# A change to a kernel

A Trainium2 kernel in raw Bass. Each change is traced through the code before it is run; then its result is given, and at the end why.

## The inputs

From the reference program:

~~~python
kernel_name = 'mk_flamingo_gated_d1_seqx_r8_9b323c'
~~~

The reference program's inputs, by name, type and shape:

~~~text
x: float32 [32, 64, 128]
ctx_1024: float32 [32, 64, 128]
mask_BxS2_bk0: bool [32, 64]
g_xattn: float32 [1]
g_ffn: float32 [1]
L0_xattn_g1: float32 [128]
L0_xattn_b1: float32 [128]
L0_xattn_g2: float32 [128]
L0_xattn_b2: float32 [128]
L0_xattn_Wq: float32 [128, 1024]
L0_xattn_Wkv: float32 [128, 2048]
L0_xattn_Wout: float32 [1024, 128]
L0_ffn_gate_w: float32 [8, 128]
L0_ffn_wi_gate: float32 [8, 512, 128]
L0_ffn_wi_up: float32 [8, 512, 128]
L0_ffn_wo: float32 [8, 128, 512]
~~~

## The kernel

This version passes the check below. Parts that the changes do not touch are left out, as marked.

~~~python
from contextlib import ExitStack
import concourse.bass as bass
from concourse import mybir
F32 = mybir.dt.float32
F32R = mybir.dt.float32r
BF16 = mybir.dt.bfloat16
U32 = mybir.dt.uint32
I32 = mybir.dt.int32
U8 = mybir.dt.uint8
ALU = mybir.AluOpType
ACT = mybir.ActivationFunctionType
AX_X = mybir.AxisListType.X
P = 128
B, S, D = 32, 64, 128
HEADS, DH = 16, 64
EPS = 1e-5
E, F = 8, 512
TOP_K = 2
N = B * S
CAP = max(int(N / E * 1.25), 1)
ROWS = TOP_K * CAP
SLOTS = E * ROWS
SCALE = 1.0 / float(DH) ** 0.5
MASKED = 1e30
GB = 4
NG = B // GB
HALVES = 2 * GB
PAIRS = 4
GT = GB * S
# ... lines 30 to 32 left out
FC = F // P
SC = ROWS // P
NT = N // P
HEADS_OF_SLOT = {2: (0, 3), 3: (3, 6), 4: (6, 9), 5: (9, 12), 6: (12, 14), 7: (14, 16)}
assert ROWS % P == 0 and CAP <= 512 and NG % 2 == 0
def flamingo_block(nc, x, ctx_in, mask, g_xattn, g_ffn, g1, b1, g2, b2, Wq, Wkv, Wout,
                   gate_w, wi_gate, wi_up, wo, out):
    with ExitStack() as ctx:
        def sb(name, shape, dt=F32, scope=ctx):
            return scope.enter_context(nc.sbuf_tensor(name, shape, dt))
        def bank(name):
            return ctx.enter_context(nc.psum_tensor(name, [P, 512], F32))
        def sem(name):
            return ctx.enter_context(nc.semaphore(name))
# ... lines 47 to 49 left out
        y_tokens = nc.dram_tensor("y_tokens", (TOP_K * N, D), F32).ap()
        x1_tokens = nc.dram_tensor("x1_tokens", (N, D), F32).ap()
        ident = sb("ident", [P, P])
        before = sb("before", [P, P], BF16)
# ... lines 54 to 67 left out
        A = sb("A", [P, 2, HEADS, D], F32R)
        Bw = sb("Bw", [P, 2, HEADS, D], F32R)
        tok = sb("tok", [P, 2, GB, D])
        X = sb("X", [P, 2, 2, GB, D], F32R)
        XT = sb("XT", [P, 2, 2, GB, P], F32R)
# ... lines 73 to 76 left out
        mask_u8 = sb("mask_u8", [1, 2, GT], U8)
        mask_g = sb("mask_g", [1, 2, GB, S], BF16)
# ... lines 79 to 109 left out
        wts_all = sb("wts_all", [P, NT, TOP_K])
        row_i = sb("row_i", [P, 2, SC], U32)
        with ExitStack() as first:
            wq_sb = sb("wq_sb", [P, HEADS * DH], F32, first)
            wkv_sb = sb("wkv_sb", [P, 2 * HEADS * DH], F32, first)
            wout_sb = sb("wout_sb", [P, HEADS // 2, D], F32, first)
            gate_sb = sb("gate_sb", [E, D], F32, first)
            w_t = sb("w_t", [P, 3 * HEADS // 2, P], F32, first)
            empty = sb("empty", [P, SC, ROW], F32, first)
        with ExitStack() as second:
# ... lines 120 to 133 stand in the diff
            part = sb("part", [P, NT, D], F32, fourth)
            final = sb("final", [P, NT, D], F32, fourth)
        sc_bank = [bank("sc0"), bank("sc1")]
        tr_bank = bank("tr")
        px_bank = bank("pxb")
        q_bank = [bank("q0"), bank("q1")]
        y_bank = bank("yb")
        r_bank = bank("rb")
        setup_banks = [sc_bank[0], sc_bank[1], tr_bank, px_bank, q_bank[0], q_bank[1]]
        in_qkv, in_wout, in_affine, in_small = sem("in_qkv"), sem("in_wout"), sem("in_affine"), sem("in_small")
        in_tok = [sem("in_tok0"), sem("in_tok1")]
        in_resid = [sem("in_resid0"), sem("in_resid1")]
        empty_ready, slots_empty = sem("empty_ready"), sem("slots_empty")
        const_step, consts = sem("const_step"), sem("consts")
        gate_copied, tanh_done = sem("gate_copied"), sem("tanh_done")
        wt_done, wt_copied = sem("wt_done"), sem("wt_copied")
        ab_done, ab_hi, ab_lo = sem("ab_done"), sem("ab_hi"), sem("ab_lo")
        gate_done = sem("gate_done")
        stats_step, rstd_step = sem("stats_step"), sem("rstd_step")
        normed_done, scaled_done, tok_done = sem("normed_done"), sem("scaled_done"), sem("tok_done")
        X_hi, X_lo = sem("X_hi"), sem("X_lo")
        xt_done, xt_hi, xt_lo = sem("xt_done"), sem("xt_hi"), sem("xt_lo")
        q_done, q_hi, q_lo = sem("q_done"), sem("q_hi"), sem("q_lo")
        mask_ready = sem("mask_ready")
        s_done, max_done, exp_done = sem("s_done"), sem("max_done"), sem("exp_done")
        recip_done, norm_done = sem("recip_done"), sem("norm_done")
        tr_done, tr_hi, tr_lo = sem("tr_done"), sem("tr_hi"), sem("tr_lo")
        px_done, px_hi, px_lo = sem("px_done"), sem("px_hi"), sem("px_lo")
        y_done, y_copied, yt_done = sem("y_done"), sem("y_copied"), sem("yt_done")
        x1_done, t_stats_step, t_rstd_step = sem("x1_done"), sem("t_stats_step"), sem("t_rstd_step")
        xn_done, xnt_done, xnt_copied = sem("xn_done"), sem("xnt_done"), sem("xnt_copied")
        logits_done, route_step, place_step = sem("logits_done"), sem("route_step"), sem("place_step")
        gap_done, ratio_done, wts_done = sem("gap_done"), sem("ratio_done"), sem("wts_done")
        onehot_done, pos_done, counts_step = sem("onehot_done"), sem("pos_done"), sem("counts_step")
        slot_done = sem("slot_done")
        x1_stored, in_x1, wts_kept = [sem("x1_stored0"), sem("x1_stored1")], sem("in_x1"), sem("wts_kept")
# ... lines 170 to 180 stand in the diff
        def apart(eng):
            eng.sem_inc(waits_met, 1)
        def schedule(eng, body):
            body(0, 0, False, False, True, True)
            body(1, 1, True, False, True, True)
            with eng.Fori(1, NG // 2 - 1) as it:
                body(it * 2, 0, True, True, True, True)
                body(it * 2 + 1, 1, True, True, True, True)
# ... lines 189 to 202 stand in the diff
        def _(sp):
            def load_tok(n, p):
                sp.dma_start(tok[0:S, p], ctx_in[n * GB:(n + 1) * GB].rearrange("b s d -> s b d")).then_inc(in_tok[p], 16)
                sp.dma_start(tok[S:P, p], x[n * GB:(n + 1) * GB].rearrange("b s d -> s b d")).then_inc(in_tok[p], 16)
                sp.dma_start(mask_u8[:, p], mask[n * GB:(n + 1) * GB].rearrange("b s -> (b s)").unsqueeze(0)
                             ).then_inc(in_tok[p], 16)
            def load_resid(n, p):
                sp.dma_start(x1[:, p], x_flat[n * GT:(n + 1) * GT, :].rearrange("(c p) d -> p c d", p=P)
                             ).then_inc(in_resid[p], 16)
            sp.dma_start(wq_sb[:], Wq).then_inc(in_qkv, 16)
            load_tok(0, 0)
            sp.dma_start(wkv_sb[:], Wkv).then_inc(in_qkv, 16)
            sp.dma_start(wout_sb[:], Wout.rearrange("(c p) e -> p c e", p=P)).then_inc(in_wout, 16)
# ... lines 216 to 218 left out
            sp.wait_ge(empty_ready, 2)
            for e in range(E):
                sp.dma_start(x_slots[e * ROWS:(e + 1) * ROWS, :].rearrange("(c p) d -> p c d", p=P),
                             empty[:]).then_inc(slots_empty, 16)
            for c in range(TOP_K * NT // 4):
                sp.dma_start(y_tokens[c * 512:(c + 1) * 512, :].rearrange("(c p) d -> p c d", p=P),
                             empty[:, 0:4, 0:D]).then_inc(slots_empty, 16)
# ... lines 226 to 231 stand in the diff
                sp.dma_start(x1_tokens[n * GT:(n + 1) * GT, :].rearrange("(c p) d -> p c d", p=P), x1[:, p]
                             ).then_inc(x1_stored[p], 16)
            for n in range(2, NG):
                p = n % 2
                store_x1(n - 2, p)
# ... lines 237 to 242 stand in the diff
                load_resid(n, p)
                sp.wait_ge(scattered[p], n // 2 * 16 * TC * TOP_K)
                sp.sem_inc(xn_free, 1)
            def load_expert(e, p):
                for j, w in enumerate((wi_gate, wi_up)):
                    sp.dma_start(ew[:, p, j], w[bass.ds(e, 1)].rearrange("o (c p) d -> p (o c) d", p=P)
                                 ).then_inc(in_ew[p], 16)
                sp.dma_start(ew[:, p, 2], wo[bass.ds(e, 1)].rearrange("o d (c f) -> d (o c) f", c=FC)
                             ).then_inc(in_ew[p], 16)
            def load_inputs(e, p):
                sp.dma_start(xe[:, p], x_slots[bass.ds(e * ROWS, ROWS), :].rearrange("(c p) d -> p c d", p=P)
                             ).then_inc(in_xe[p], 16)
            sp.wait_ge(s_done, LAST)
# ... lines 256 to 259 left out
            for p in range(2):
                sp.wait_ge(scattered[p], 16 * TOP_K * NT // 2)
            load_inputs(0, 0)
            load_inputs(1, 1)
            for p in range(2):
# ... lines 265 to 274 stand in the diff
                next_expert(it * 2 + 1, 1)
            sp.wait_ge(y_sent, 16 * SC * E)
            for r in range(4):
                for k in range(TOP_K):
                    row = k * N + r * 512
                    sp.dma_start(y_pick[:, k, 4 * r:4 * r + 4], y_tokens[row:row + 512, :].rearrange(
                        "(c p) d -> p c d", p=P)).then_inc(picked[r], 16)
            for r in range(4):
                sp.wait_ge(final_done, 4 * r + 4)
                sp.dma_start(out_flat[r * 512:(r + 1) * 512, :].rearrange("(c p) d -> p c d", p=P),
                             final[:, 4 * r:4 * r + 4]).then_inc(stored, 16)
            sp.wait_ge(stored, 64)
        @block.gpsimd
        def _(pool):
# ... lines 289 to 292 left out
            for s in (wts_kept, counts_step, y_copied):
                pool.sem_inc(s, 1)
            pool.sem_inc(xn_free, 2)
# ... lines 296 to 320 left out
            const(pool.affine_select(out=row_offset[:], in_=row_offset[:], compare_op=ALU.is_gt, fill=float(N),
                                     base=CAP, pattern=[[-P, SC]], channel_multiplier=-1))
# ... lines 323 to 326 left out
            pool.sem_inc(consts, 1)
            def ln_rstd(n):
                pool.wait_ge(stats_step, n * 2 * GB + 2 * GB)
                apart(pool)
                pool.tensor_scalar(var_adj[:], moments[:, :, 1], var_scale[:, 0:1], var_eps[:, 0:1],
# ... lines 332 to 362 stand in the diff
            def normalise(u, i):
                pool.wait_ge(recip_done, u + 1)
                pool.tensor_tensor(probs[:, i % 2], probs[:, i % 2],
                                   rsums[:, i % 2].unsqueeze(2).broadcast_to((P, PAIRS, P)), ALU.mult
                                   ).then_inc(norm_done, 1)
            def token_rstd(n):
                pool.wait_ge(t_stats_step, n * 2 * TC + 2 * TC)
                apart(pool)
# ... lines 371 to 373 left out
            def number_tokens(n, p):
                pool.wait_ge(xn_free, n + 1)
                apart(pool)
                pool.tensor_copy(xn[:, p, :, D], token_f[:, bass.ds(n * TC, TC)]).then_inc(xn_done, 1)
            def count_tokens(n):
# ... lines 379 to 385 left out
                pool.tensor_copy(wts_all[:, bass.ds(n * TC, TC), :], wts_g[:]).then_inc(wts_kept, 1)
            def scatter(n, p, k):
# ... lines 388 to 390 left out
                for c in range(TC):
                    i = TOP_K * c + k
                    pool.indirect_dma_start(x_slots, bass.IndirectOffsetOnAxis(slot[:, p, i:i + 1], 0),
                                            xn[:, p, c], None, bounds_check=SLOTS - 1, oob_is_err=False
                                            ).then_inc(scattered[p], 16)
            pool.wait_ge(slots_empty, 16 * (E + TOP_K * NT // 4))
            def group(g, p, y, tail, ln, more):
                for i in range(HALVES):
                    normalise(g * HALVES + i, i)
                    if tail and i == 0:
                        token_rstd(g - 2)
                        number_tokens(g - 2, p)
# ... lines 403 to 412 stand in the diff
                        scatter(g - 2, p, 0)
                    if tail and i == 7:
                        scatter(g - 2, p, 1)
            schedule(pool, group)
            for n in (NG - 2, NG - 1):
                token_rstd(n)
                number_tokens(n, n % 2)
# ... lines 420 to 441 stand in the diff
            act.dma_start(gains[:, 1:2], g_ffn.partition_broadcast(P)).then_inc(in_small, 16)
            act.dma_start(gate_sb[:], gate_w).then_inc(in_small, 16)
            act.wait_ge(in_small, 48)
            act.activation(tanhs[:], gains[:], ACT.Tanh).then_inc(tanh_done, 1)
            for k in range(6):
                act.wait_ge(wt_done, k + 1)
                act.copy(flat(w_t[:, 4 * k:4 * k + 4]), setup_banks[k][:]).then_inc(wt_copied, 1)
# ... lines 449 to 454 stand in the diff
                h0 = 8 * (k % 4 // 2) + k % 2
                dst = (A if k < 4 else Bw)[:, 0, h0:h0 + 7:2]
                act.activation(dst, setup_banks[k % 6][:].rearrange("p (h d) -> p h d", h=4), ACT.Copy,
                               scale=SCALE if k < 4 else 1.0).then_inc(ab_hi, 1)
            for k in range(8):
                ab_round(k)
            xt_round(1, 1, y_bank)
            def q_round(n, p, k):
                act.wait_ge(q_done, n * 8 + k + 1)
                act.copy(q[:, p, 0, :, 2 * k:2 * k + 2, :].rearrange("p b h s -> p h b s"),
                         q_bank[k % 2][:].rearrange("p (h b s) -> p h b s", h=2, b=GB)).then_inc(q_hi, 1)
# ... lines 466 to 476 left out
            def probs_round(v, i, early):
                act.wait_ge(tr_done, v + 1)
                if not early:
                    act.wait_ge(px_done, v - 1)
                act.copy(probs_t[:, i % 2, 0], tr_bank[:]).then_inc(tr_hi, 1)
            def px_round(v, p, i):
                b, hf = divmod(i, 2)
                act.wait_ge(px_done, v + 1)
                act.copy(flat(px[:, p, 0, b, 8 * hf:8 * hf + 8]), px_bank[:]).then_inc(px_hi, 1)
            def copy_y(n):
                act.wait_ge(y_done, n + 1)
                act.copy(flat(yt[:]), y_bank[:, 0:GT]).then_inc(y_copied, 1)
            def copy_xnt(n):
                act.wait_ge(xnt_done, n + 1)
                act.copy(flat(xn_t[:]), r_bank[:, 0:GT]).then_inc(xnt_copied, 1)
# ... lines 492 to 494 left out
            act.wait_ge(slots_empty, 16 * (E + TOP_K * NT // 4))
            def group(g, p, y, tail, ln, more):
                start = isinstance(g, int) and g == 0
                for i in range(HALVES):
                    u = g * HALVES + i
# ... lines 500 to 505 stand in the diff
                        probs_round(u - 1, (i - 1) % 2, start and i < 3)
                    if tail and i == 2:
                        copy_xnt(g - 2)
                    if tail and i == 4:
                        gate_ratio(g - 2)
                    if y and i == 7:
                        copy_y(g - 1)
                    if ln and i == 7:
                        xt_round(g + 2, p, r_bank)
            schedule(act, group)
# ... lines 516 to 552 stand in the diff
                for t, (a, b) in enumerate(((0, 0), (0, 1), (1, 0))):
                    mm = pe.matmul(o, w(a), v(b), start=start and t == 0, stop=stop and t == 2, **kw)
                return mm
            pe.wait_ge(consts, 1)
            pe.wait_ge(in_qkv, 32)
            for k in range(6):
                for j in range(4):
                    c = 4 * k + j
                    src = wq_sb[:, c * P:(c + 1) * P] if c < 8 else wkv_sb[:, (c - 8) * P:(c - 7) * P]
                    mm = pe.transpose(setup_banks[k][:, j * P:(j + 1) * P], src, ident[:])
                mm.then_inc(wt_done, 1)
            def transpose_tok(n, p, dst):
                pe.wait_ge(tok_done, n + 1)
                for b in range(GB):
                    mm = pe.transpose(dst[:, b * P:(b + 1) * P], tok[:, p, b], ident[:])
                mm.then_inc(xt_done, 1)
            transpose_tok(0, 0, r_bank)
            pe.wait_ge(in_small, 48)
            pe.transpose(y_bank[:, 0:E], gate_sb[:], ident[0:E, 0:E]).then_inc(gate_done, 1)
            pe.wait_ge(in_wout, 16)
            pe.wait_ge(wt_copied, 6)
            for k in range(8):
                if k >= 6:
                    pe.wait_ge(ab_lo, k - 5)
                for j in range(4):
# ... lines 578 to 583 left out
                    mm = pe.matmul(setup_banks[k % 6][:, j * P:(j + 1) * P], lhs, rhs, start=True, stop=True)
                mm.then_inc(ab_done, 1)
            def project(n, p, k, fresh=False):
                if not fresh:
                    pe.wait_ge(q_lo, n * 8 + k - 1)
                for h in (2 * k, 2 * k + 1):
                    mm = product(q_bank[k % 2][:, (h % 2) * GT:(h % 2 + 1) * GT], lambda a: A[:, a, h],
                                 lambda b: XT[:, p, b, :, S:P], GT)
                mm.then_inc(q_done, 1)
# ... lines 593 to 598 left out
            def scores(g, p, u, i, early):
                b, hf = divmod(i, 2)
                if i == 0:
                    pe.wait_ge(q_lo, g * 8 + 8)
                    pe.wait_ge(mask_ready, g + 1)
# ... lines 604 to 608 left out
                for j in range(PAIRS):
                    h = 2 * (PAIRS * hf + j)
                    mm = product(s[:, j], lambda a: flat(q[:, p, a, b, h:h + 2]), lambda c: XT[:, p, c, b], P,
                                 start=False, stop=j == PAIRS - 1, skip_group_check=True)
                mm.then_inc(s_done, 1)
            def transpose_probs(v, i, early):
                pe.wait_ge(norm_done, v + 1)
                if not early:
                    pe.wait_ge(tr_lo, v)
                for j in range(PAIRS):
                    mm = pe.transpose(tr_bank[:, j * P:(j + 1) * P], probs[:, i % 2, j], ident[:])
                mm.then_inc(tr_done, 1)
            def mix(v, p, i, early):
                pe.wait_ge(tr_lo, v + 1)
# ... lines 623 to 626 left out
                product(px_bank[:], lambda a: X[:, p, a, i // 2], lambda b: probs_t[:, i % 2, b], 512
                        ).then_inc(px_done, 1)
            mix_group = [0]
            def out_heads(n, p, h0, h1):
                if h0 == 0:
                    pe.wait_ge(px_lo, n * HALVES + HALVES)
                    pe.wait_ge(y_copied, n + 1)
                for h in range(h0, h1):
                    mm = product(y_bank[:, 0:GT], lambda a: Bw[:, a, h], lambda b: px[:, p, b, :, h], GT,
                                 start=h == 0, stop=h == HEADS - 1)
                if h1 == HEADS:
                    mm.then_inc(y_done, 1)
            def transpose_y(n):
                pe.wait_ge(y_copied, n + 2)
                for c in range(TC):
                    mm = pe.transpose(r_bank[:, c * P:(c + 1) * P], yt[:, c], ident[:])
                mm.then_inc(yt_done, 1)
            def transpose_xn(n, p):
                pe.wait_ge(xn_done, n * (TC + 1) + TC + 1)
                for c in range(TC):
                    mm = pe.transpose(r_bank[:, c * P:(c + 1) * P], xn[:, p, c, 0:D], ident[:])
                mm.then_inc(xnt_done, 1)
            def route_logits(n):
                pe.wait_ge(xnt_copied, n + 1)
                for c in range(TC):
                    mm = pe.matmul(r_bank[:, c * E:(c + 1) * E], xn_t[:, c], gate_t[:], start=True, stop=True)
                mm.then_inc(logits_done, 1)
            def positions(n):
                pe.wait_ge(onehot_done, n + 1)
                pe.wait_ge(counts_step, n * TC + 1)
                for c in range(TC):
# ... lines 658 to 662 left out
                    mm = pe.matmul(o, ones[:], counts[:], start=False, stop=True)
                mm.then_inc(pos_done, 1)
            def group(g, p, y, tail, ln, more):
                start = isinstance(g, int) and g == 0
                for i in range(HALVES):
# ... lines 668 to 690 left out
                    if not (start and i < 2):
                        mix(u - 2, p if i >= 2 else 1 - p, (i - 2) % HALVES, start and i == 2)
# ... lines 693 to 696 left out
            mix(LAST - 2, 1, HALVES - 2, False)
            transpose_probs(LAST - 1, 1, False)
            transpose_xn(NG - 2, 0)
            mix(LAST - 1, 1, HALVES - 1, False)
# ... lines 701 to 773 stand in the diff
                dve.wait_ge(in_tok[p], loads * 48)
                for b in range(GB):
                    dve.bn_stats(stats[:, b], tok[:, p, b]).then_inc(stats_step, 1)
                dve.wait_ge(stats_step, n * 2 * GB + GB)
                if not isinstance(n, int):
                    apart(dve)
                for b in range(GB):
                    dve.bn_aggr(moments[:, b], stats[:, b]).then_inc(stats_step, 1)
            def ln_normalise(n, p):
                dve.wait_ge(rstd_step, n * 2 + 2)
                for b in range(GB):
                    ins = dve.tensor_scalar(tok[:, p, b], tok[:, p, b], moments[:, b, 0:1], rstd[:, b:b + 1],
                                            ALU.subtract, ALU.mult)
                ins.then_inc(normed_done, 1)
            def rest(out_lo, full, hi, wait_for, value, done, scale=None):
                dve.wait_ge(wait_for, value)
                if scale is None:
                    dve.tensor_tensor(out_lo, full, hi.bitcast(F32), ALU.subtract).then_inc(done, 1)
                else:
                    dve.scalar_tensor_tensor(out_lo, full, scale, hi.bitcast(F32), ALU.mult, ALU.subtract
# ... lines 794 to 801 stand in the diff
            dve.tensor_copy(gate_t[:], y_bank[:, 0:E]).then_inc(gate_copied, 1)
            xt_rest(0, 0, r_bank)
            for k in range(8):
                dst = A if k < 4 else Bw
                h0 = 8 * (k % 4 // 2) + k % 2
                rest(dst[:, 1, h0:h0 + 7:2], setup_banks[k % 6][:].rearrange("p (h d) -> p h d", h=4),
                     dst[:, 0, h0:h0 + 7:2], ab_hi, k + 1, ab_lo, SCALE if k < 4 else None)
            xt_rest(1, 1, y_bank)
# ... lines 810 to 834 left out
            def residual(n, p, nh):
                dve.wait_ge(yt_done, n + 1)
                dve.wait_ge(in_resid[p], nh * 16 + 16)
                dve.scalar_tensor_tensor(flat(x1[:, p]), r_bank[:, 0:GT], tanhs[:, 0:1], flat(x1[:, p]),
                                         ALU.mult, ALU.add).then_inc(x1_done, 1)
# ... lines 840 to 846 left out
            def token_norm(n, p):
                dve.wait_ge(t_rstd_step, n * 2 + 2)
                dve.wait_ge(xn_free, n + 1)
                for c in range(TC):
                    dve.tensor_scalar(xn[:, p, c, 0:D], x1[:, p, c], t_moments[:, c, 0:1], t_rstd[:, c:c + 1],
                                      ALU.subtract, ALU.mult).then_inc(xn_done, 1)
            ROUTE = 6
            def route(n):
# ... lines 855 to 864 left out
                dve.tensor_tensor(gap[:], top[:, :, 1], top[:, :, 0], ALU.subtract).then_inc(gap_done, 1)
# ... lines 866 to 873 left out
            def place(n, p):
# ... lines 875 to 893 left out
                dve.tensor_scalar(wts_g[:], wts[:], tanhs[:, 1:2], None, ALU.mult).then_inc(wts_done, 1)
# ... lines 895 to 898 left out
            def group(g, p, y, tail, ln, more):
                start = isinstance(g, int) and g == 0
                gh = g // 2 if isinstance(g, int) else half[0]
                for i in range(HALVES):
# ... lines 903 to 906 left out
                    if not (start and i < 2):
                        px_rest(u - 2, p if i >= 2 else 1 - p, (i - 2) % HALVES)
                    if not (not more and i == 7):
                        row_max(u + 1, i + 1, start and i < 1)
                    if not (start and i < 1):
                        probs_rest(u - 1, i - 1)
                    if tail and i == 0:
                        residual(g - 2, p, gh - 1)
                    if tail and i == 1:
# ... lines 916 to 921 stand in the diff
                        ln_normalise(g + 2, p)
                    if tail and i == 6:
                        place(g - 2, p)
                    if ln and i == 7:
                        xt_rest(g + 2, p, r_bank)
# ... lines 927 to 929 left out
            with dve.Fori(1, NG // 2 - 1) as it:
                half[0] = it
                group(it * 2, 0, True, True, True, True)
                group(it * 2 + 1, 1, True, True, True, True)
            group(NG - 2, 0, True, True, False, True)
            group(NG - 1, 1, True, True, False, False)
            residual(NG - 2, 0, NG // 2 - 1)
            px_rest(LAST - 2, 1, HALVES - 2)
            probs_rest(LAST - 1, 1)
            token_norm(NG - 2, 0)
# ... lines 940 to 979 stand in the diff
                dve.wait_ge(picked[r], 16 * TOP_K)
                for c in range(4 * r, 4 * r + 4):
                    dve.scalar_tensor_tensor(part[:, c], y_pick[:, 0, c], wts_all[:, c, 0:1], x1_all[:, c],
                                             ALU.mult, ALU.add).then_inc(part_done, 1)
                dve.wait_ge(part_done, 4 * r + 4)
                for c in range(4 * r, 4 * r + 4):
                    dve.scalar_tensor_tensor(final[:, c], y_pick[:, 1, c], wts_all[:, c, 1:2], part[:, c],
                                             ALU.mult, ALU.add).then_inc(final_done, 1)
# ... lines 988 to 1006 left out
~~~

## The check

Each version is built for the chip and then run in the instruction-level simulator with its race detector on. The run must end, and the outputs must be finite and agree with the reference within bounds. A version can fail by a data race, a semaphore race, a deadlock, NaN or inf, wrong values, a read of memory that it has not written, or a refusal by the build. The simulator fills memory that was never written with NaN and refuses most reads of bytes that still belong to an earlier tile. The race detector takes semaphore waits and drains, with what follows from them, as order. Queue order serves between TensorE's matmuls and transposes, except in the row-tile case below; on another engine it does not order a compute instruction's write after an earlier compute instruction's read, whatever the distance. It also counts as data races, when nothing orders them, two engines on one PSUM bank and 32-partition quadrant, reads included; two matmuls from different row tiles of one tiling mode into one bank and quadrant; and two Pool instructions in which different Q7 cores both read or both write the same 16 partitions, the cores being counted from each operand's start partition. A wait on an engine's compute instruction covers its earlier compute instructions. Most reads of SBUF or PSUM bytes last written under another tensor's name are refused, padding included.

## Change 1, to the kernel above

~~~diff
--- before.py
+++ after.py
@@ -120,14 +120,15 @@
             px = sb("px", [P, 2, 2, GB, HEADS, S], F32R, second)
             q = sb("q", [P, 2, 2, GB, HEADS, S], F32R, second)
         with ExitStack() as third:
-            hid = sb("hid", [P, 2, 2, FC, ROWS], F32R, third)
-            hid_full = sb("hid_full", [P, 2, ROWS], F32, third)
+            hid = sb("hid", [P, TOP_K, 2, FC, CAP], F32R, third)
+            hid_full = sb("hid_full", [P, 4, CAP], F32, third)
+            yet = sb("yet", [P, ROWS], F32, third)
             ye = sb("ye", [P, 2, SC, D], F32, third)
             silu = sb("silu", [P, 2, CAP], F32, third)
             xe_t = sb("xe_t", [P, 2, 2, SC * P], F32R, third)
             xe = sb("xe", [P, 2, SC, ROW], F32, third)
+            ewt = sb("ewt", [P, 2, 3, 2, FC, P], F32R, third)
             ew = sb("ew", [P, 2, 3, FC, P], F32, third)
-            ewt = sb("ewt", [P, 2, 3, 2, FC, P], F32R, third)
             x1_all = sb("x1_all", [P, NT, D], F32, third)
         with ExitStack() as fourth:
             y_pick = sb("y_pick", [P, TOP_K, NT, D], F32, fourth)
@@ -170,11 +171,10 @@
         scattered, xn_free = [sem("scattered0"), sem("scattered1")], sem("xn_free")
         in_ew = [sem("in_ew0"), sem("in_ew1")]
         in_xe = [sem("in_xe0"), sem("in_xe1")]
-        ewt_done, ewt_hi, ewt_lo = sem("ewt_done"), sem("ewt_hi"), sem("ewt_lo")
-        xet_done, xet_hi, xet_lo, rows_done = sem("xet_done"), sem("xet_hi"), sem("xet_lo"), sem("rows_done")
+        turned, turned_hi, turned_lo, rows_done = sem("turned"), sem("turned_hi"), sem("turned_lo"), sem("rows_done")
         gu_done, silu_done, hid_done = sem("gu_done"), sem("silu_done"), sem("hid_done")
         hid_hi, hid_lo = sem("hid_hi"), sem("hid_lo")
-        ye_done, ye_copied, ye_free, y_sent = sem("ye_done"), sem("ye_copied"), sem("ye_free"), sem("y_sent")
+        yet_done, yet_copied, ye_done, ye_copied, ye_free, y_sent = sem("yet_done"), sem("yet_copied"), sem("ye_done"), sem("ye_copied"), sem("ye_free"), sem("y_sent")
         waits_met = sem("waits_met")
         picked = [sem(f"picked{r}") for r in range(4)]
         part_done, final_done, stored = sem("part_done"), sem("final_done"), sem("stored")
@@ -189,14 +189,27 @@
             body(NG - 2, 0, True, True, False, True)
             body(NG - 1, 1, True, True, False, False)
         def experts(eng, body):
-            body(0, 0, True, True)
-            with eng.Fori(0, E // 2 - 1) as it:
-                body(it * 2 + 1, 1, False, True)
-                body(it * 2 + 2, 0, False, True)
-            body(E - 1, 1, False, False)
+            body(0, 0, 1)
+            body(1, 1, 2)
+            with eng.Fori(1, E // 2 - 1) as it:
+                body(it * 2, 0, it + 1)
+                body(it * 2 + 1, 1, it + 2)
+            body(E - 2, 0, E // 2)
+            body(E - 1, 1, None)
+        TURNS = 5
+        TURN_AFTER = {1: 0, 3: 1, 4: 2, 5: 3, 6: 4}
+        UNITS = TOP_K * FC
         def flat(ap):
             names = "abcdef"[:ap.ndim - 1]
             return ap.rearrange(f"p {' '.join(names)} -> p ({' '.join(names)})")
+        def turned_into(part, p, j):
+            if j < 3:
+                return flat(ewt[:, p, j, part])
+            return xe_t[:, p, part, 0:512] if j == 3 else xe_t[:, p, part, 512:ROWS]
+        def turn_bank(e, j):
+            if isinstance(e, int) and e == 0:
+                return (sc_bank[0], sc_bank[1], q_bank[0], r_bank, tr_bank)[j]
+            return r_bank if j % 2 else tr_bank
         LAST = NG * HALVES
         block = ctx.enter_context(nc.Block())
         @block.sync
@@ -226,6 +239,7 @@
             for n in range(2, 5):
                 sp.wait_ge(xt_done, n - 1)
                 sp.wait_ge(X_lo, n - 1)
+                sp.wait_ge(mask_ready, n - 1)
                 load_tok(n, n % 2)
             def store_x1(n, p):
                 sp.wait_ge(x1_done, n + 1)
@@ -237,6 +251,7 @@
                 if n + 3 < NG:
                     sp.wait_ge(xt_done, n + 2)
                     sp.wait_ge(X_lo, n + 2)
+                    sp.wait_ge(mask_ready, n + 2)
                     load_tok(n + 3, 1 - p)
                 sp.wait_ge(x1_stored[p], n // 2 * 16)
                 sp.wait_ge(xn_done, (n - 1) * (TC + 1))
@@ -265,10 +280,9 @@
                 sp.wait_ge(x1_stored[p], NG // 2 * 16)
             sp.dma_start(x1_all[:], x1_tokens.rearrange("(c p) d -> p c d", p=P)).then_inc(in_x1, 16)
             def next_expert(e, p):
-                sp.wait_ge(ewt_done, e * 3 + 3)
+                sp.wait_ge(turned, e * TURNS + TURNS)
                 load_expert(e + 2, p)
                 sp.wait_ge(rows_done, e + 1)
-                sp.wait_ge(xet_done, e * 2 + 2)
                 load_inputs(e + 2, p)
             with sp.Fori(0, E // 2 - 1) as it:
                 next_expert(it * 2, 0)
@@ -332,31 +346,25 @@
                                    ALU.mult, ALU.add).then_inc(rstd_step, 1)
                 pool.wait_ge(rstd_step, n * 2 + 1)
                 pool.tensor_tensor(rstd[:], var_adj[:], minus_half[:], ALU.pow).then_inc(rstd_step, 1)
-            def ln_affine(n, p):
+            def ln_gain(n, p):
                 pool.wait_ge(normed_done, n + 1)
                 pool.tensor_tensor(tok[:, p], tok[:, p], affine[:, 0:1, :].broadcast_to((P, GB, D)),
                                    ALU.mult).then_inc(scaled_done, 1)
+            def ln_shift(n, p):
                 pool.wait_ge(scaled_done, n + 1)
                 pool.tensor_tensor(tok[:, p], tok[:, p], affine[:, 1:2, :].broadcast_to((P, GB, D)),
                                    ALU.add).then_inc(tok_done, 1)
-            def split_tok(n, p, fresh=False):
-                if not fresh:
-                    pool.wait_ge(px_done, (n - 1) * HALVES)
-                pool.wait_ge(tok_done, n + 1)
-                apart(pool)
-                pool.tensor_copy(X[:, p, 0], tok[:, p]).then_inc(X_hi, 1)
+            def split_tok(n, p):
                 pool.wait_ge(X_hi, n + 1)
                 pool.tensor_tensor(X[:, p, 1], tok[:, p], X[:, p, 0].bitcast(F32), ALU.subtract).then_inc(X_lo, 1)
-            def group_mask(n, p):
-                pool.tensor_scalar(mask_g[:, p].rearrange("a b s -> a (b s)"), mask_u8[:, p], MASKED, MASKED,
-                                   ALU.mult, ALU.subtract).then_inc(mask_ready, 1)
             ln_rstd(0)
             pool.wait_ge(in_affine, 4 * 16)
-            ln_affine(0, 0)
+            ln_gain(0, 0)
+            ln_shift(0, 0)
             ln_rstd(1)
-            ln_affine(1, 1)
-            group_mask(0, 0)
-            split_tok(0, 0, fresh=True)
+            ln_gain(1, 1)
+            ln_shift(1, 1)
+            split_tok(0, 0)
             pool.memset(empty[:], 0.0).then_inc(empty_ready, 1)
             pool.wait_ge(empty_ready, 1)
             pool.memset(empty[:, :, D:ROW], EMPTY).then_inc(empty_ready, 1)
@@ -403,10 +411,11 @@
                     if ln and i == 2:
                         ln_rstd(g + 2)
                     if more and i == 3:
-                        group_mask(g + 1, 1 - p)
-                        split_tok(g + 1, 1 - p, fresh=isinstance(g, int) and g == 0)
+                        split_tok(g + 1, 1 - p)
                     if ln and i == 4:
-                        ln_affine(g + 2, p)
+                        ln_gain(g + 2, p)
+                    if ln and i == 5:
+                        ln_shift(g + 2, p)
                     if tail and i == 5:
                         count_tokens(g - 2)
                     if tail and i == 6:
@@ -420,22 +429,36 @@
                 count_tokens(n)
                 scatter(n, n % 2, 0)
                 scatter(n, n % 2, 1)
-            def expert(e, p, first, more):
-                for f in range(FC):
-                    pool.wait_ge(hid_hi, e * FC + f + 1)
-                    pool.tensor_tensor(hid[:, p, 1, f], hid_full[:, f % 2], hid[:, p, 0, f].bitcast(F32),
-                                       ALU.subtract).then_inc(hid_lo, 1)
-                if not first:
-                    pool.wait_ge(y_sent, e * 16 * SC)
-                pool.sem_inc(ye_free, 1)
+            def hidden_rest(e, u):
+                k, f = divmod(u, FC)
+                pool.wait_ge(hid_hi, e * UNITS + u + 1)
+                pool.tensor_tensor(hid[:, k, 1, f], hid_full[:, u % 4], hid[:, k, 0, f].bitcast(F32),
+                                   ALU.subtract).then_inc(hid_lo, 1)
+            def send_rows(e, p, c):
+                pool.indirect_dma_start(y_tokens, bass.IndirectOffsetOnAxis(row_i[:, p, c:c + 1], 0),
+                                        ye[:, p, c], None, bounds_check=TOP_K * N - 1, oob_is_err=False
+                                        ).then_inc(y_sent, 16)
+            def rows_copied(e):
                 pool.wait_ge(rows_done, e + 1)
                 pool.wait_ge(ye_copied, e * 2 + 2)
                 apart(pool)
-                for c in range(SC):
-                    pool.indirect_dma_start(y_tokens, bass.IndirectOffsetOnAxis(row_i[:, p, c:c + 1], 0),
-                                            ye[:, p, c], None, bounds_check=TOP_K * N - 1, oob_is_err=False
-                                            ).then_inc(y_sent, 16)
+            def expert(e, p, number):
+                first = isinstance(e, int) and e == 0
+                if not first:
+                    if not (isinstance(e, int) and e == 1):
+                        pool.wait_ge(y_sent, (e - 1) * 16 * SC)
+                    pool.sem_inc(ye_free, 1)
+                for u in range(UNITS):
+                    hidden_rest(e, u)
+                    if not first and u == FC - 1:
+                        rows_copied(e - 1)
+                    if not first and u >= FC - 1:
+                        send_rows(e - 1, 1 - p, u - FC + 1)
             experts(pool, expert)
+            pool.wait_ge(y_sent, (E - 1) * 16 * SC)
+            rows_copied(E - 1)
+            for c in range(SC):
+                send_rows(E - 1, 1, c)
         @block.scalar
         def _(act):
             act.dma_start(gains[:, 0:1], g_xattn.partition_broadcast(P)).then_inc(in_small, 16)
@@ -449,6 +472,12 @@
             def xt_round(n, p, src):
                 act.wait_ge(xt_done, n + 1)
                 act.copy(flat(XT[:, p, 0]), src[:]).then_inc(xt_hi, 1)
+            def X_round(n, p):
+                if not (isinstance(n, int) and n < 2):
+                    act.wait_ge(px_done, (n - 1) * HALVES)
+                act.wait_ge(tok_done, n + 1)
+                act.copy(X[:, p, 0], tok[:, p]).then_inc(X_hi, 1)
+            X_round(0, 0)
             xt_round(0, 0, r_bank)
             def ab_round(k):
                 act.wait_ge(ab_done, k + 1)
@@ -500,6 +529,8 @@
                     softmax(u, i, start and i < 2)
                     if more:
                         q_round(g + 1, 1 - p, i)
+                    if more and i == 3:
+                        X_round(g + 1, 1 - p)
                     if not (start and i < 2):
                         px_round(u - 2, p if i >= 2 else 1 - p, (i - 2) % HALVES)
                     if not (start and i < 1):
@@ -516,37 +547,45 @@
             px_round(LAST - 2, 1, HALVES - 2)
             probs_round(LAST - 1, 1, False)
             px_round(LAST - 1, 1, HALVES - 1)
-            def weights_round(e, p, j):
-                act.wait_ge(ewt_done, e * 3 + j + 1)
-                act.copy(flat(ewt[:, p, j, 0]), tr_bank[:]).then_inc(ewt_hi, 1)
+            def turn_round(e, p, j):
+                act.wait_ge(turned, e * TURNS + j + 1)
+                dst = turned_into(0, p, j)
+                act.copy(dst, turn_bank(e, j)[:, 0:dst.shape[1]]).then_inc(turned_hi, 1)
             copy_xnt(NG - 2)
             gate_ratio(NG - 2)
             copy_y(NG - 1)
             for j in range(3):
-                weights_round(0, 0, j)
+                turn_round(0, 0, j)
             copy_xnt(NG - 1)
             gate_ratio(NG - 1)
-            def inputs_round(e, p):
-                act.wait_ge(xet_done, e * 2 + 1)
-                act.copy(xe_t[:, p, 0, 0:512], r_bank[:]).then_inc(xet_hi, 1)
-                act.wait_ge(xet_done, e * 2 + 2)
-                act.copy(xe_t[:, p, 0, 512:ROWS], tr_bank[:, 0:ROWS - 512]).then_inc(xet_hi, 1)
-            def hid_round(e, p, f):
-                act.wait_ge(hid_done, e * 2 * FC + 2 * f + 2)
-                act.copy(hid[:, p, 0, f], hid_full[:, f % 2]).then_inc(hid_hi, 1)
-            inputs_round(0, 0)
-            def expert(e, p, first, more):
-                for i in range(2 * FC):
-                    act.wait_ge(gu_done, e * 2 * FC + i + 1)
-                    act.activation(silu[:, i % 2], sc_bank[i % 2][:, 0:CAP], ACT.Silu).then_inc(silu_done, 1)
-                    if i in (2, 4, 6):
-                        hid_round(e, p, i // 2 - 1)
-                        if more:
-                            weights_round(e + 1, 1 - p, i // 2 - 1)
-                hid_round(e, p, FC - 1)
-                if more:
-                    inputs_round(e + 1, 1 - p)
+            turn_round(0, 0, 3)
+            turn_round(0, 0, 4)
+            def hid_round(e, u):
+                k, f = divmod(u, FC)
+                act.wait_ge(hid_done, e * UNITS + u + 1)
+                act.copy(hid[:, k, 0, f], hid_full[:, u % 4]).then_inc(hid_hi, 1)
+            def copy_yet(e, k):
+                act.wait_ge(yet_done, e * TOP_K + k + 1)
+                act.copy(yet[:, k * CAP:(k + 1) * CAP], px_bank[:, 0:CAP]).then_inc(yet_copied, 1)
+            def expert(e, p, number):
+                first = isinstance(e, int) and e == 0
+                for u in range(UNITS):
+                    act.wait_ge(gu_done, e * UNITS + u + 1)
+                    act.activation(silu[:, u % 2], sc_bank[u % 2][:, 0:CAP], ACT.Silu).then_inc(silu_done, 1)
+                    if not (first and u == 0):
+                        if u == 0:
+                            hid_round(e - 1, UNITS - 1)
+                        else:
+                            hid_round(e, u - 1)
+                    if u == 3 and not first:
+                        copy_yet(e - 1, 1)
+                    if u == 6:
+                        copy_yet(e, 0)
+                    if number is not None and u in TURN_AFTER:
+                        turn_round(e + 1, 1 - p, TURN_AFTER[u])
             experts(act, expert)
+            hid_round(E - 1, UNITS - 1)
+            copy_yet(E - 1, 1)
         @block.tensor
         def _(pe):
             def product(o, w, v, n, start=True, stop=True, **kw):
@@ -701,73 +740,74 @@
             route_logits(NG - 2)
             out_heads(NG - 1, 1, 0, HEADS)
             positions(NG - 2)
-            def transpose_weights(e, p, j, loaded):
+            def turn(e, p, j, number):
+                if not (isinstance(e, int) and e == 0):
+                    pe.wait_ge(turned_lo, e * TURNS + j - 1)
                 if j == 0:
-                    pe.wait_ge(in_ew[p], loaded)
-                pe.wait_ge(ewt_lo, e * 3 + j) if not (isinstance(e, int) and e * 3 + j == 0) else pe.wait_ge(tr_lo, LAST)
-                for c in range(FC):
-                    mm = pe.transpose(tr_bank[:, c * P:(c + 1) * P], ew[:, p, j, c], ident[:])
-                mm.then_inc(ewt_done, 1)
-            def transpose_inputs(e, p, loaded):
-                pe.wait_ge(in_xe[p], loaded)
-                pe.wait_ge(ewt_lo, e * 3 + 3)
-                for c in range(SC):
-                    b, o = (r_bank, c) if c < 4 else (tr_bank, 0)
-                    mm = pe.transpose(b[:, o * P:(o + 1) * P], xe[:, p, c, 0:D], ident[:])
-                    if c == 3:
-                        mm.then_inc(xet_done, 1)
-                mm.then_inc(xet_done, 1)
-            transpose_weights(0, 0, 0, 48)
+                    pe.wait_ge(in_ew[p], number * 48)
+                if j == 3:
+                    pe.wait_ge(in_xe[p], number * 16)
+                chunks = (ew[:, p, j, c] for c in range(FC)) if j < 3 else (
+                    xe[:, p, c, 0:D] for c in range((j - 3) * 4, min(SC, (j - 2) * 4)))
+                for c, chunk in enumerate(chunks):
+                    mm = pe.transpose(turn_bank(e, j)[:, c * P:(c + 1) * P], chunk, ident[:])
+                mm.then_inc(turned, 1)
+            turn(0, 0, 0, 1)
             pe.wait_ge(slot_done, NG - 1)
             transpose_y(NG - 1)
-            transpose_weights(0, 0, 1, 48)
+            turn(0, 0, 1, 1)
             transpose_xn(NG - 1, 1)
-            transpose_weights(0, 0, 2, 48)
+            turn(0, 0, 2, 1)
             route_logits(NG - 1)
             positions(NG - 1)
             pe.wait_ge(slot_done, NG)
-            transpose_inputs(0, 0, 16)
-            def expert(e, p, first, more):
-                eh = e // 2 if isinstance(e, int) else expert_half[0]
-                pe.wait_ge(xet_lo, e * 2 + 2)
-                for i in range(2 * FC):
-                    f, k = divmod(i, 2)
-                    if not (first and i < 2):
-                        pe.wait_ge(hid_done, e * 2 * FC + i - 1)
-                    for j, b in enumerate((sc_bank[i % 2], q_bank[i % 2])):
-                        mm = product(b[:, 0:CAP], lambda a: ewt[:, p, j, a, f],
-                                     lambda c: xe_t[:, p, c, k * CAP:(k + 1) * CAP], CAP)
-                    mm.then_inc(gu_done, 1)
-                    if more and i in (1, 3, 5):
-                        transpose_weights(e + 1, 1 - p, i // 2, eh * 48 + 48)
-                if more:
-                    transpose_inputs(e + 1, 1 - p, eh * 16 + 16)
-                pe.wait_ge(hid_lo, (e + 1) * FC)
-                if not first:
+            turn(0, 0, 3, 1)
+            turn(0, 0, 4, 1)
+            def gate_up(e, p, u):
+                k, f = divmod(u, FC)
+                if not (isinstance(e, int) and e == 0 and u < 2):
+                    pe.wait_ge(hid_done, e * UNITS + u - 1)
+                for j, b in enumerate((sc_bank[u % 2], q_bank[u % 2])):
+                    mm = product(b[:, 0:CAP], lambda a: ewt[:, p, j, a, f],
+                                 lambda c: xe_t[:, p, c, k * CAP:(k + 1) * CAP], CAP)
+                mm.then_inc(gu_done, 1)
+            def down(e, p, k):
+                pe.wait_ge(hid_lo, e * UNITS + (k + 1) * FC)
+                if not (isinstance(e, int) and e == 0 and k == 0):
+                    pe.wait_ge(yet_copied, e * TOP_K + k)
+                if k == 0 and not (isinstance(e, int) and e == 0):
+                    pe.wait_ge(ye_copied, e * 2)
+                for f in range(FC):
+                    mm = product(px_bank[:, 0:CAP], lambda a: ewt[:, p, 2, a, f], lambda b: hid[:, k, b, f], CAP,
+                                 start=f == 0, stop=f == FC - 1)
+                mm.then_inc(yet_done, 1)
+            def turn_back(e):
+                pe.wait_ge(yet_copied, e * TOP_K + 2)
+                if not (isinstance(e, int) and e == 0):
                     pe.wait_ge(ye_copied, e * 2)
                 for c in range(SC):
-                    b, o = (y_bank, c) if c < 4 else (px_bank, 0)
-                    for f in range(FC):
-                        mm = product(b[:, o * P:(o + 1) * P], lambda a: hid[:, p, a, f, c * P:(c + 1) * P],
-                                     lambda w: ewt[:, p, 2, w, f], P, start=f == 0, stop=f == FC - 1)
+                    b, o = (y_bank, c) if c < 4 else (px_bank, 3)
+                    mm = pe.transpose(b[:, o * P:(o + 1) * P], yet[:, c * P:(c + 1) * P], ident[:])
                     if c == 3:
                         mm.then_inc(ye_done, 1)
                 mm.then_inc(ye_done, 1)
-            expert_half = [0]
-            def with_half(e, p, first, more):
-                expert_half[0] = half_of(e, p)
-                expert(e, p, first, more)
-            loop = [None]
-            def half_of(e, p):
-                if isinstance(e, int):
-                    return (e + 1) // 2
-                return loop[0] + 1
-            with_half(0, 0, True, True)
-            with pe.Fori(0, E // 2 - 1) as it:
-                loop[0] = it
-                with_half(it * 2 + 1, 1, False, True)
-                with_half(it * 2 + 2, 0, False, True)
-            with_half(E - 1, 1, False, False)
+            def expert(e, p, number):
+                first = isinstance(e, int) and e == 0
+                for u in range(UNITS):
+                    if u == 0:
+                        pe.wait_ge(turned_lo, e * TURNS + TURNS)
+                    gate_up(e, p, u)
+                    if u == 1 and not first:
+                        down(e - 1, 1 - p, 1)
+                    if u == 3 and not first:
+                        turn_back(e - 1)
+                    if u == 5:
+                        down(e, p, 0)
+                    if number is not None and u in TURN_AFTER:
+                        turn(e + 1, 1 - p, TURN_AFTER[u], number)
+            experts(pe, expert)
+            down(E - 1, 1, 1)
+            turn_back(E - 1)
         @block.vector
         def _(dve):
             def ln_stats(n, p, loads):
@@ -794,8 +834,12 @@
                                              ).then_inc(done, 1)
             def xt_rest(n, p, src):
                 rest(flat(XT[:, p, 1]), src[:], flat(XT[:, p, 0]), xt_hi, n + 1, xt_lo)
+            def group_mask(n, p):
+                dve.tensor_scalar(mask_g[:, p].rearrange("a b s -> a (b s)"), mask_u8[:, p], MASKED, MASKED,
+                                  ALU.mult, ALU.subtract).then_inc(mask_ready, 1)
             ln_stats(0, 0, 1)
             ln_normalise(0, 0)
+            group_mask(0, 0)
             ln_stats(1, 1, 1)
             ln_normalise(1, 1)
             dve.wait_ge(gate_done, 1)
@@ -916,6 +960,8 @@
                         token_norm(g - 2, p)
                     if ln and i == 2:
                         ln_stats(g + 2, p, gh + 2)
+                    if more and i == 3:
+                        group_mask(g + 1, 1 - p)
                     if tail and i == 3:
                         route(g - 2)
                     if ln and i == 4:
@@ -940,40 +986,43 @@
             px_rest(LAST - 1, 1, HALVES - 1)
             route(NG - 2)
             place(NG - 2, 0)
-            def weights_rest(e, p, j):
-                rest(flat(ewt[:, p, j, 1]), tr_bank[:], flat(ewt[:, p, j, 0]), ewt_hi, e * 3 + j + 1, ewt_lo)
-            weights_rest(0, 0, 0)
+            def turn_rest(e, p, j):
+                dst, hi = turned_into(1, p, j), turned_into(0, p, j)
+                rest(dst, turn_bank(e, j)[:, 0:dst.shape[1]], hi, turned_hi, e * TURNS + j + 1, turned_lo)
+            turn_rest(0, 0, 0)
             residual(NG - 1, 1, NG // 2 - 1)
-            weights_rest(0, 0, 1)
+            turn_rest(0, 0, 1)
             token_norm(NG - 1, 1)
-            weights_rest(0, 0, 2)
+            turn_rest(0, 0, 2)
             route(NG - 1)
             place(NG - 1, 1)
-            def inputs_rest(e, p):
-                rest(xe_t[:, p, 1, 0:512], r_bank[:], xe_t[:, p, 0, 0:512], xet_hi, e * 2 + 1, xet_lo)
-                rest(xe_t[:, p, 1, 512:ROWS], tr_bank[:, 0:ROWS - 512], xe_t[:, p, 0, 512:ROWS],
-                     xet_hi, e * 2 + 2, xet_lo)
-            inputs_rest(0, 0)
-            def expert(e, p, first, more):
-                for i in range(2 * FC):
-                    f, k = divmod(i, 2)
-                    dve.wait_ge(silu_done, e * 2 * FC + i + 1)
-                    if k == 0 and not (first and f < 2):
-                        dve.wait_ge(hid_lo, e * FC + f - 1)
-                    dve.tensor_tensor(hid_full[:, f % 2, k * CAP:(k + 1) * CAP], silu[:, i % 2],
-                                      q_bank[i % 2][:, 0:CAP], ALU.mult).then_inc(hid_done, 1)
-                    if more and i in (2, 4, 6):
-                        weights_rest(e + 1, 1 - p, i // 2 - 1)
-                if more:
-                    inputs_rest(e + 1, 1 - p)
+            turn_rest(0, 0, 3)
+            turn_rest(0, 0, 4)
+            def copy_rows(e, p):
+                dve.wait_ge(ye_done, e * 2 + 1)
+                dve.tensor_copy(flat(ye[:, p, 0:4]), y_bank[:]).then_inc(ye_copied, 1)
+                dve.wait_ge(ye_done, e * 2 + 2)
+                dve.tensor_copy(ye[:, p, 4], px_bank[:, 3 * P:4 * P]).then_inc(ye_copied, 1)
+            def expert(e, p, number):
+                first = isinstance(e, int) and e == 0
+                for u in range(UNITS):
+                    dve.wait_ge(silu_done, e * UNITS + u + 1)
+                    if not (first and u < 4):
+                        dve.wait_ge(hid_lo, e * UNITS + u - 3)
+                    dve.tensor_tensor(hid_full[:, u % 4], silu[:, u % 2], q_bank[u % 2][:, 0:CAP], ALU.mult
+                                      ).then_inc(hid_done, 1)
+                    if u == 4 and not first:
+                        if not (isinstance(e, int) and e == 1):
+                            dve.wait_ge(ye_free, e - 1)
+                        copy_rows(e - 1, 1 - p)
+                    if number is not None and u in TURN_AFTER:
+                        turn_rest(e + 1, 1 - p, TURN_AFTER[u])
                 if not first:
                     dve.wait_ge(ye_free, e)
                 dve.tensor_tensor(row_i[:, p], xe[:, p, :, D], row_offset[:], ALU.add).then_inc(rows_done, 1)
-                dve.wait_ge(ye_done, e * 2 + 1)
-                dve.tensor_copy(flat(ye[:, p, 0:4]), y_bank[:]).then_inc(ye_copied, 1)
-                dve.wait_ge(ye_done, e * 2 + 2)
-                dve.tensor_copy(ye[:, p, 4], px_bank[:, 0:D]).then_inc(ye_copied, 1)
             experts(dve, expert)
+            dve.wait_ge(ye_free, E - 1)
+            copy_rows(E - 1, 1)
             dve.wait_ge(in_x1, 16)
             dve.wait_ge(wts_kept, NG + 1)
             for r in range(4):
~~~

### Trace

1. Hunks in order.
- SBUF scope `third`: `hid` becomes [P, TOP_K, 2, FC, CAP], `hid_full` [P, 4, CAP], new `yet` [P, ROWS], `ewt` moves before `ew`.
- Semaphores: `ewt_*` and `xet_*` merge into `turned`, `turned_hi`, `turned_lo`; new `yet_done`, `yet_copied`.
- `experts` passes `number`; new `TURNS`, `TURN_AFTER`, `UNITS`, `turned_into`, `turn_bank` (expert 0: sc0, sc1, q0, rb, tr).
- Sync: `mask_ready` waits before `load_tok`; `next_expert` waits on `turned`.
- Pool: `ln_affine` split in two; the X copy and `group_mask` leave; new `hidden_rest`, `send_rows`.
- Act: `X_round`, `turn_round`, `hid_round`, `copy_yet`.
- PE: `turn`, `gate_up`, `down` into `px_bank`, `turn_back`.
- DVE: `group_mask`, `turn_rest`, `copy_rows`.

2. Constants. N = 2048, CAP = 320, ROWS = 640, SC = 5, FC = 4, NG = 8, LAST = 64, UNITS = 8, TURNS = 5.

3. Scope `third` over `second`. The four scopes open one after another, so they start at the same place. `px` and `q` are each 16·16·64·4 = 65536 bytes: `px` at 0 to 65536 (slot p=1 from 32768), `q` at 65536 to 131072. New offsets: `hid` 20480, `hid_full` 5120 (to 25600), `yet` 2560 (28160), `ye` 5120 (33280), `silu` 2560 (35840), `xe_t` 10240 (46080), `xe` about 5160 with ROW near 129 (about 51240), `ewt` 24576 (to about 75820), `ew` 12288 (to about 88100), `x1_all` 8192. So `ew` lies wholly in `q`, and its load follows `sp.wait_ge(s_done, LAST)`. `ewt[:, 0]` lies at about 51240 to 63530, inside `px[:, 1]`. Is `px[:, 1]` still live when `ewt[:, 0]` is first written? Act runs `copy_y(NG - 1)` (wait `y_done` ≥ 8) before `turn_round(0, 0, 0)`, and `out_heads(NG - 1, 1, 0, HEADS)` raises that count after its last read of `px`. DVE's half follows through `turned_hi`. `xe` in `px[:, 1]` is loaded after `scattered[1]` is full, which needs the routing of group 7, itself behind `y_done`. Ordered. The scope stays smaller than `second`.

4. `X_round` and `group_mask`. `X_round(g + 1)` keeps the `px_done` and `tok_done` waits. For g = 1, at i = 3, it needs `px_done` ≥ 8, that is mix 7, issued by PE at i = 1 of group 1 on `probs_round(7)`, which Act runs at i = 0. No cycle. `X_lo` still follows `X_hi`, so `load_tok` stays behind the Act read of `tok`. `load_tok(2, 0)` waits `mask_ready` ≥ 1, met in setup; `load_tok(3, 1)` waits ≥ 2, met at group 0, i = 3. DVE reads `mask_u8` after its own `in_tok` wait in `ln_stats` for that group. The PE reads of `mask_g` stand in omitted lines 604 to 608; DVE's earlier `row_max` waits presumably sit on `s_done`, in omitted lines.

5. `turn(0, 0, 0, 1)`. The old first transpose waited `pe.wait_ge(tr_lo, LAST)` and wrote `tr_bank`. The new one skips `turned_lo` for e = 0, waits only `in_ew[0]` ≥ 48, and writes `sc_bank[0]`. Last readers: softmax of u = 62 (bank 0) and u = 63 (bank 1). `transpose_probs(LAST - 1, 1, False)` waits `norm_done` ≥ 64, behind `recip_done` and the exponentials. Both score banks are free. `q_bank[0]` for j = 2: last read by `q_round` and its DVE half for group 7, covered by `pe.wait_ge(q_lo, g * 8 + 8)` in `scores` with g = 7. `r_bank` for j = 3 follows `slot_done` ≥ 8; `tr_bank` for j = 4 follows `mix(LAST - 1)` with `tr_lo` ≥ 64. No cycle: `turned` 1 precedes `transpose_y(7)`; Act copies after `copy_y(7)`; DVE then runs `residual(7)`.

6. Steady turns. Expert 1: j = 0 into `tr_bank` waits `turned_lo` ≥ 4, while the last `tr_bank` user, turn (0, 4), is count 5. The line `pe.wait_ge(turned_lo, e * TURNS + TURNS)` at u = 0 gives ≥ 5 first, which covers it and also frees sc0, sc1, q0 for `gate_up`. j = 1 waits ≥ 5, j = 2 ≥ 6 (frees j = 0), j = 3 ≥ 7, j = 4 ≥ 8. Each bank is drained. `number`: turn(1) uses 1 (48 on `in_ew[1]`), turn(2) uses 2, loop it = 1 gives turn(3) 2 and turn(4) 3, it = 2 gives 3 and 4, turn(7) 4. Each equals the load count of its parity.

7. Overwrite of `ewt[:, 1 - p]` while `down(e - 1, 1 - p, 1)` reads `ewt[:, 1 - p, 2]` at u = 1. Turn j = 0 comes after it in PE order and j = 2 at u = 4; Act's write waits on `turned`, which covers earlier PE instructions. `xe_t[:, 1 - p]` was last read in expert e − 1. `next_expert` needs `turned` ≥ 5e + 5 and `rows_done` ≥ e + 1, so both readers of `xe` and `ew` are finished.

8. `silu`, `hid_full`, `hid`. `gate_up` waits `hid_done` ≥ 8e + u − 1, the unit two back on the same banks and `silu` slot. DVE waits `hid_lo` ≥ 8e + u − 3 for slot u % 4; `hid_lo` follows `hid_hi`. `hid` is single-buffered across experts. Write of `hid[:, 1, 0, 0]` (u = 4) needs `hid_done` ≥ 8e + 5, behind `gu_done` of u = 4, issued after `down(e - 1, ·, 1)`. Writes of `hid[:, 0]` follow `gu_done` of expert e, after `down(e - 1, ·, 0)`. Both hold. `down` waits `hid_lo` ≥ 8e + 4 or 8e + 8, the full k half.

9. `px_bank` with three users. `down(e, 0)` (columns 0:320) waits `yet_copied` ≥ 2e and `ye_copied` ≥ 2e, so DVE's read of columns 384:512 is over. `down(e - 1, 1)` waits `yet_copied` ≥ 2e − 1; DVE's read for e − 2 was covered at `down(e - 1, 0)`. `turn_back(e - 1)` waits `yet_copied` ≥ 2e. Act against DVE: `copy_yet(e, 0)` follows `yet_done` 2e + 1, behind `ye_copied` ≥ 2e; `copy_rows` follows `ye_done`, behind `yet_copied`. The Trainium skill, PSUM — Partial Sum Buffer, states that reads from two engines on one bank and quadrant collide; none overlap here. `yet` is rewritten after `yet_done` 2e + 1, issued after `turn_back(e - 1)`. First use of `px_bank` follows `px_lo` ≥ 64; `y_bank` follows `y_copied` ≥ 9.

10. Cycle search for e = 1. PE u = 1 needs `hid_lo` ≥ 8: Act `hid_round(0, 7)` at u = 0, Pool finishes expert 0 with no sends. PE u = 3 needs `yet_copied` ≥ 2: Act at u = 3 after `gu_done` 12, already issued. Pool after u = 3 needs `ye_copied` ≥ 2: DVE u = 4 needs `silu_done` 13, `hid_lo` ≥ 9, then `ye_done` 2. All available. PE u = 5 `down(1, 0)` needs `hid_lo` ≥ 12, raised before Pool stalls. Progress holds.

11. `ye_free`, `y_sent`. Pool at expert e waits `y_sent` ≥ (e − 1)·80, all sends of experts up to e − 2, and only then issues the five sends of e − 1 (u = 3 to 7, c = 0 to 4). No later DMA can fill the count. `ye_free` = e then means sends up to e − 2 landed: `row_i[:, p]` of e waits ≥ e, `ye` of e − 1 waits ≥ e − 1 (sends of e − 3, same slot). Tail: `ye_free` ≥ 7, `y_sent` ≥ 560, final 640 = 16·5·8, matching Sync.

12. Values and operands. `down` computes `ewt[2].T @ hid` = [d, tokens of k]; `yet` holds k·320 onward; `turn_back` yields rows in slot order. `down` uses a 320-column output, within one bank. Act writing F32R `X` matches its `XT` copy; `group_mask` on DVE reads SBUF U8 on one partition and writes BF16; Pool touches no PSUM. The semaphore count drops by three and gains two.

13. Weighing. No certain fault follows from the printed lines. The riskiest new access is the first write of `ewt[:, 0]` over `px[:, 1]`, closed by `act.wait_ge(y_done, n + 1)` in `copy_y(NG - 1)`; next is `px_bank`, closed by `pe.wait_ge(ye_copied, e * 2)` in `down`. The version is expected to pass.

Verdict before the run: it passes the check (chance of passing: 66 in 100).

### Result

The version passed the check.

## Why change 1 passed

A near version failed with a data race:

~~~text
PsumBankConflict: PSUM bank conflict (core 0): PE WRITE(pxb) and the earlier DVE READ(pxb) both use PSUM bank 3, partitions 0-31, and nothing orders them: the earlier instruction is DVE instruction #741 and engine PE is only synchronized with DVE instructions through #737.
Prior Instruction I-6480 : DVE TensorCopy wait:S[ye_done]>=2 out=[dt.float32@ye_set+512:[[1280, 128], [1, 128]]] in=[dt.float32@pxb_set+384:[[512, 128], [1, 128]]]  update:S[ye_copied]++1
[cut]
~~~

From that version to this one:

~~~diff
--- before.py
+++ after.py
@@ -776,4 +776,6 @@
                 if not (isinstance(e, int) and e == 0 and k == 0):
                     pe.wait_ge(yet_copied, e * TOP_K + k)
+                if k == 0 and not (isinstance(e, int) and e == 0):
+                    pe.wait_ge(ye_copied, e * 2)
                 for f in range(FC):
                     mm = product(px_bank[:, 0:CAP], lambda a: ewt[:, p, 2, a, f], lambda b: hid[:, k, b, f], CAP,
~~~

The weakest place is `px_bank`, which the change gives three kinds of user: `down` writes columns 0:320, `turn_back` writes columns 384:512, and Act (`copy_yet`) and DVE (`copy_rows`) read it. The deciding rule is in the check's text and in the Trainium skill, PSUM — Partial Sum Buffer: two engines on one bank and 32-partition quadrant collide even on disjoint columns, so PSUM is guarded by bank and not by address. The message agrees with that page.

The near version lacked `if k == 0 and not (isinstance(e, int) and e == 0): pe.wait_ge(ye_copied, e * 2)` in `down`. Its prior instruction I-6480 waits `ye_done`>=2 and reads `pxb_set+384`, which is `dve.tensor_copy(ye[:, p, 4], px_bank[:, 3 * P:4 * P])` in `copy_rows(0, 0)`. The PE write is cut from the message; it is likely `down(1, 1, 0)` at u = 5. Its other waits, `hid_lo` ≥ 12 and `yet_copied` ≥ 2, do not reach that DVE copy. With the added line PE waits `ye_copied` ≥ 2, which is the count raised by I-6480 itself. The k = 1 call needs no such wait, because the preceding k = 0 call already covered the last DVE read. The version was not run on a chip.

The trace in hindsight. Step 9 decided it: it named `ye_copied` ≥ 2e in `down(e, 0)` as the guard against DVE's read of columns 384:512, the line whose absence produced the near version's conflict. Step 12 holds in "drops by three and gains two", since six names merge into three and two are new: six names go (`ewt_done`, `ewt_hi`, `ewt_lo`, `xet_done`, `xet_hi`, `xet_lo`) and five come, a net fall of one. Step 3 rested on a guess, "ROW near 129", and on scopes sharing a start address; step 4 rested on left-out lines for `mask_g`; step 5 on left-out `softmax` waits. The pass settles these for the simulator's race detector only.

To carry over. When a change packs a second result into unused columns of a PSUM bank, check that every TensorE write to that bank and quadrant is ordered after the last read by each other engine, disjoint columns included (an earlier TensorE wait that covers the read serves too), as the k = 0 call of `down` after the first expert waits here on `ye_copied` for DVE as well as `yet_copied` for Act.
